# A change to a kernel

A Trainium2 kernel in Tile for eight cores. Each change is traced through the code before it is run; then its result is given, and at the end why.

## The inputs

From the reference program:

~~~python
kernel_name = 'mk_conv_seq_d2_conv_nchw512_r4_beae93'
~~~

The reference program's inputs, by name, type and shape, before any split over the cores:

~~~text
x: bfloat16 [16, 128, 32, 32]
L0_conv_norm_w: bfloat16 [128]
L0_conv_norm_b: bfloat16 [128]
L0_conv_qkv_w: bfloat16 [384, 128]
L0_conv_qkv_b: bfloat16 [384]
L0_conv_proj_w: bfloat16 [128, 128]
L0_conv_proj_b: bfloat16 [128]
L1_conv_norm1_w: bfloat16 [1, 128, 1, 1]
L1_conv_conv_w: bfloat16 [128, 128]
L1_conv_conv_b: bfloat16 [128]
L1_conv_norm2_w: bfloat16 [1, 128, 1, 1]
L1_conv_ffn_w1: bfloat16 [512, 128]
L1_conv_ffn_b1: bfloat16 [512]
L1_conv_ffn_w2: bfloat16 [128, 512]
L1_conv_ffn_b2: bfloat16 [128]
~~~

## The kernel

This version passes the check below.

~~~python
import concourse.bass as bass
import concourse.tile as tile
from concourse import mybir
from concourse.libnrt import (
    PhysicalAddress,
    get_dma_mask_from_physical,
    logical_to_physical_core_id,
)
F32 = mybir.dt.float32
BF16 = mybir.dt.bfloat16
I32 = mybir.dt.int32
ACTF = mybir.ActivationFunctionType
ALU = mybir.AluOpType
ET = mybir.EngineType
C = 128
L = 1024
NIMG = 2
BLOCKS = [(0, 0, 512), (0, 512, 512), (1, 0, 256), (1, 512, 512), (1, 256, 256)]
NB = len(BLOCKS)
NMID = 3
MCOLS = [sum(w for _, _, w in BLOCKS[:b]) for b in range(NMID + 1)]
PIECES = [[(c, 256) for c in range(0, w, 256)] for _, _, w in BLOCKS]
LAG = 2
UG = 3
TAIL = (
    "3A 0E 4V 4N 4O 3B 0e 4n 2E 3b 4L 0F 0S 3C 4l 0G 0T 1E 4R 2F 1e 3D 4r 1F 4A 3E 2S 1S 4B 4b 1G 3e 1T 4C 3F 3S 4D 3G 4E 4F 3T 4S"
)
WARM = (8, 1, 3)
MID_WARM = (6, 4)
WARM_COLS = {False: 768, True: 256}
SAFE = 82944.0
def input_shard_spec():
    return {"x": (("core_a", "core_b", "hbm"), None, None, None)}
def kernel(tc, ins, outs):
    nc = tc.nc
    ins = {k: v[tuple(slice(None) for _ in v.shape)] for k, v in ins.items()}
    out = outs[0][:, :, :, :]
    out_v = out.rearrange("(r i) c h w -> i c r (h w)", i=NIMG)
    x_v = ins["x"].rearrange("i c h w -> i c (h w)")
    from contextlib import ExitStack
    with ExitStack() as es:
        cst = es.enter_context(tc.tile_pool(name="cst", bufs=1))
        stg = es.enter_context(tc.tile_pool(name="stg", bufs=1))
        ppool = es.enter_context(tc.tile_pool(name="pp", bufs=6))
        wk = es.enter_context(tc.tile_pool(name="wk", bufs=2))
        wl = es.enter_context(tc.tile_pool(name="wl", bufs=1))
        fb = es.enter_context(tc.tile_pool(name="fb", bufs=2))
        ps_m = es.enter_context(
            tc.tile_pool(name="ps_m", bufs=2, space=bass.MemoryType.PSUM)
        )
        s_scope = es.enter_context(ExitStack())
        ps_s = s_scope.enter_context(
            tc.tile_pool(name="ps_s", bufs=2, space=bass.MemoryType.PSUM)
        )
        tail = {}
        def misc(shape=(C, 512), dt=F32):
            if tail:
                tail["n"] += 1
                if tail["n"] % 3 == 0:
                    return tail["t"].tile(list(shape), dt, name="misc", tag="t")
            return ps_m.tile(list(shape), dt, name="misc", tag="m")
        def stile():
            return ps_s.tile([C, UG * 512], F32, name="sps", tag="s")
        parts = [(b, k) for b in range(NB) for k in range(len(PIECES[b]))]
        sem_of = {p: a for a, p in enumerate(parts)}
        recv = {(b, k): stg.tile([C, 8, PIECES[b][k][1]], BF16, name=f"recv{b}{k}") for b, k in parts}
        ysb = {(b, k): stg.tile([C, PIECES[b][k][1]], BF16, name=f"ysb{b}{k}") for b, k in parts}
        cc = es.enter_context(
            tc.collective(
                replica_groups=[list(range(8))],
                shared_outs=[r[:] for r in recv.values()],
                sems=len(parts),
            )
        )
        ms = tc.manual_schedule(engines={ET.PE, ET.Activation, ET.DVE, ET.Pool})
        es.enter_context(ms)
        xs = [cst.tile([C, L], BF16, name=f"x{i}") for i in range(NIMG)]
        nc.sync.dma_start(out=xs[0][:, 0:512], in_=x_v[0, :, 0:512])
        nc.scalar.dma_start(out=xs[0][:, 512:1024], in_=x_v[0, :, 512:1024])
        qw_nat = cst.tile([C, 3, C], BF16, name="qw_nat")
        nc.sync.dma_start(
            out=qw_nat[:], in_=ins["L0_conv_qkv_w"].rearrange("(t p) c -> p t c", p=C)
        )
        NV = 11
        vecs = cst.tile([NV, C], BF16, name="vecs")
        vec_srcs = [
            ins["L0_conv_norm_w"],
            ins["L0_conv_norm_b"],
            ins["L0_conv_proj_b"],
            ins["L1_conv_conv_b"],
            ins["L1_conv_ffn_b2"],
            ins["L1_conv_norm1_w"].rearrange("a c h w -> (a c h w)"),
            ins["L1_conv_norm2_w"].rearrange("a c h w -> (a c h w)"),
        ]
        qb_row = cst.tile([1, 3 * C], BF16, name="qb_row")
        nc.scalar.dma_start(out=vecs[0:1, :], in_=vec_srcs[0][None, :])
        nc.sync.dma_start(out=vecs[1:2, :], in_=vec_srcs[1][None, :])
        nc.scalar.dma_start(out=qb_row[:], in_=ins["L0_conv_qkv_b"][None, :])
        nc.scalar.preload_act_table_set("exp_and_others")
        nc.sync.dma_start(out=xs[1][:], in_=x_v[1])
        for i in range(2, 7):
            nc.sync.dma_start(out=vecs[i : i + 1, :], in_=vec_srcs[i][None, :])
        nc.sync.dma_start(
            out=vecs[7:11, :], in_=ins["L1_conv_ffn_b1"].rearrange("(t c) -> t c", c=C)
        )
        pw_nat = cst.tile([C, C], BF16, name="pw_nat")
        nc.sync.dma_start(out=pw_nat[:], in_=ins["L0_conv_proj_w"])
        cw_nat = cst.tile([C, C], BF16, name="cw_nat")
        nc.sync.dma_start(out=cw_nat[:], in_=ins["L1_conv_conv_w"])
        w1_nat = cst.tile([C, 4, C], BF16, name="w1_nat")
        nc.sync.dma_start(
            out=w1_nat[:], in_=ins["L1_conv_ffn_w1"].rearrange("(t p) c -> p t c", p=C)
        )
        w2_nat = cst.tile([C, 4 * C], BF16, name="w2_nat")
        nc.sync.dma_start(out=w2_nat[:], in_=ins["L1_conv_ffn_w2"])
        ident = cst.tile([C, C], BF16, name="ident")
        identf = cst.tile([C, C], F32, name="identf")
        nc.gpsimd.memset(identf[:], 0.0)
        nc.gpsimd.affine_select(
            out=identf[:], in_=identf[:], compare_op=ALU.not_equal, fill=1.0, base=0,
            pattern=[[-1, C]], channel_multiplier=1,
        )
        neg_half = cst.tile([C, 8], F32, name="neg_half")
        nc.gpsimd.memset(neg_half[:], -0.5)
        vT = [[cst.tile([C, 4, 8, 32], BF16, name=f"vT{i}{h}") for h in range(2)] for i in range(NIMG)]
        pw_pad = cst.tile([C, 8, 32], BF16, name="pw_pad")
        mneg = cst.tile([C, 4, 4, 32], BF16, name="mneg")
        for h in range(2):
            nc.gpsimd.memset(vT[0][h][:, :, :, 16:32], 1.0)
        nc.gpsimd.memset(mneg[:], 0.0)
        nc.gpsimd.memset(pw_pad[:], 0.0)
        ones_b = cst.tile([C, C], BF16, name="ones_b")
        nc.vector.memset(ones_b[:], 1.0)
        junk = cst.tile([C, 512], BF16, name="junk")
        nc.vector.memset(junk[:], 0.0)
        mean_col = cst.tile([C, 1], BF16, name="mean_col")
        nc.vector.memset(mean_col[:], 1.0 / C)
        wqT = cst.tile([C, 8, 32], BF16, name="wqT")
        wkT = cst.tile([C, 8, 32], BF16, name="wkT")
        wvT = cst.tile([C, 8, 16], BF16, name="wvT")
        nc.vector.memset(wqT[:], 0.0)
        nc.vector.memset(wkT[:], 0.0)
        brow = cst.tile([1, 3, 8, 32], BF16, name="brow")
        nc.vector.memset(brow[:], 0.0)
        nc.vector.memset(brow[:, 1, :, 16:17], 1.0)
        nc.vector.tensor_copy(ident[:], identf[:])
        gsum = cst.tile([C, 32], F32, name="gsum")
        nc.vector.tensor_reduce(
            out=gsum[:], in_=identf[:].rearrange("p (g k) -> p g k", k=4),
            axis=mybir.AxisListType.X, op=ALU.add,
        )
        gmat = cst.tile([C, 32, 4], F32, name="gmat")
        nc.vector.tensor_scalar(
            out=gmat[:], in0=gsum[:, :, None].to_broadcast([C, 32, 4]),
            scalar1=0.25, scalar2=None, op0=ALU.mult,
        )
        hid = [[cst.tile([C, 512], BF16, name=f"hid{i}{h}") for h in range(2)] for i in range(NIMG)]
        qT = [
            [[cst.tile([C, 512], BF16, name=f"q{i}{g}{h}") for h in range(2)] for g in range(2)]
            for i in range(NIMG)
        ]
        kT = [
            [[cst.tile([C, 512], BF16, name=f"k{i}{g}{h}") for h in range(2)] for g in range(2)]
            for i in range(NIMG)
        ]
        vcol = cst.tile([C, NV], F32, name="vcol")
        bcol = cst.tile([C, 6], F32, name="bcol")
        bvb = cst.tile([C, 2], BF16, name="bvb")
        pbias = cst.tile([C, 1], F32, name="pbias")
        pwT = cst.tile([C, 2, C], BF16, name="pwT")
        cwT = cst.tile([C, C], BF16, name="cwT")
        w1T = cst.tile([C, 4 * C], BF16, name="w1T")
        w2T = cst.tile([C, 4, C], BF16, name="w2T")
        dsel = cst.tile([C, 4], BF16, name="dsel")
        hsel = cst.tile([C, 4], BF16, name="hsel")
        hselh = cst.tile([C, 4], F32, name="hselh")
        NW, NBB, PB, CB, B2, N1W, N2W, B1 = range(8)
        gnt = {}
        def gn_stats(i, h):
            if h == 0:
                gnt[i] = cst.tile([C, 2, 6], F32, name=f"bnst{i}")
            nc.vector.bn_stats(
                out=gnt[i][:, h, :], in_=xs[i][:, 512 * h : 512 * h + 512]
            )
        def gn_mm(i):
            st = gnt[i]
            mv = wk.tile([C, 2], F32, name="mv", tag="mv")
            nc.vector.bn_aggr(out=mv[:], in_=st[:].rearrange("p a b -> p (a b)"))
            nc.vector.scalar_tensor_tensor(
                out=mv[:, 1:2], in0=mv[:, 0:1], scalar=mv[:, 0:1], in1=mv[:, 1:2],
                op0=ALU.mult, op1=ALU.add,
            )
            gnt[i] = mv
        def gn_mm2(i):
            st2 = gnt[i]
            gps = misc((C, 2))
            nc.tensor.matmul(
                gps[:], lhsT=gmat[:].rearrange("p g k -> p (g k)"), rhs=st2[:],
                start=True, stop=True,
            )
            gm = wk.tile([C, 5], F32, name="gm", tag="gm")
            nc.vector.tensor_copy(gm[:, 0:1], gps[:, 0:1])
            nc.vector.tensor_scalar(
                out=gm[:, 2:3], in0=gps[:, 0:1], scalar1=-1.0, scalar2=None, op0=ALU.mult
            )
            nc.vector.tensor_scalar(
                out=gm[:, 1:2], in0=gps[:, 1:2], scalar1=1e-5, scalar2=None, op0=ALU.add
            )
            nc.vector.scalar_tensor_tensor(
                out=gm[:, 3:4], in0=gm[:, 0:1], scalar=gm[:, 2:3], in1=gm[:, 1:2],
                op0=ALU.mult, op1=ALU.add,
            )
            rs = wk.tile([C, 3], F32, name="rs", tag="rs")
            nc.gpsimd.tensor_tensor(
                out=rs[:, 0:1], in0=gm[:, 3:4], in1=neg_half[:, 0:1], op=ALU.pow
            )
            gnt[i] = (gm, rs)
        def gn_mw(i):
            gm, rs = gnt[i]
            nc.vector.tensor_tensor(
                out=gm[:, 4:5], in0=gm[:, 0:1], in1=vcol[:, NW : NW + 1], op=ALU.mult
            )
        def gn_scale(i):
            gm, rs = gnt[i]
            nc.vector.tensor_tensor(
                out=rs[:, 1:2], in0=rs[:, 0:1], in1=vcol[:, NW : NW + 1], op=ALU.mult
            )
            nc.vector.scalar_tensor_tensor(
                out=rs[:, 2:3], in0=rs[:, 0:1], scalar=gm[:, 4:5],
                in1=vcol[:, NBB : NBB + 1], op0=ALU.mult, op1=ALU.subtract,
            )
            for h in range(2):
                nc.vector.tensor_scalar(
                    out=hid[i][h][:],
                    in0=xs[i][:, 512 * h : 512 * h + 512],
                    scalar1=rs[:, 1:2], scalar2=rs[:, 2:3],
                    op0=ALU.mult, op1=ALU.subtract,
                )
                if (i, h) == (0, 0):
                    nc.vector.tensor_copy(bcol[:], sa[:, 128:134])
        def qk_mm(dst_ps, i, s, g, h):
            w = (wqT, wkT)[s]
            nc.tensor.matmul(
                dst_ps,
                lhsT=w[:, 4 * g : 4 * g + 4, :].rearrange("c h k -> c (h k)"),
                rhs=hid[i][h][:], start=True, stop=True,
            )
        def qk_evac(src_ps, i, s, g, h, act=False):
            dst = (qT, kT)[s][i][g][h][:]
            bias = bcol[:, 2 * s + g : 2 * s + g + 1]
            if act:
                nc.scalar.activation(out=dst, in_=src_ps, func=ACTF.Identity, bias=bias)
            else:
                nc.vector.tensor_scalar(
                    out=dst, in0=src_ps, scalar1=bias, scalar2=None, op0=ALU.add,
                )
        def warm_up(sp, cols):
            nc.tensor.matmul(
                sp[:, 0:cols], lhsT=ones_b[:], rhs=junk[:, 0:cols],
                start=True, stop=True,
            )
        wt = stile()
        for r in range(WARM[0]):
            warm_up(wt, 512)
        gn_stats(0, 0)
        gn_stats(0, 1)
        gn_mm(0)
        gn_mm2(0)
        warm_up(wt, 512)
        st = stile()
        tp = st[:, 0:192].bitcast(BF16)
        sa = st[:, 512:1024]
        vps = st[:, 1024:1040].bitcast(BF16)
        nc.tensor.transpose(vps[:, 0:2], vecs[0:2, :], ident[0:2, 0:2])
        for t in range(3):
            nc.tensor.transpose(tp[:, C * t : C * t + C], qw_nat[:, t, :], ident[:])
        tpv = tp.rearrange("c (h k) -> c h k", k=48)
        nc.vector.tensor_copy(vcol[:, 0:2], vps[:, 0:2])
        nc.vector.tensor_copy(wqT[:, :, 0:16], tpv[:, :, 0:16])
        gn_mw(0)
        nc.vector.tensor_copy(wkT[:, :, 0:16], tpv[:, :, 16:32])
        qbv = qb_row[:].rearrange("p (h s k) -> p s h k", s=3, k=16)
        nc.scalar.activation(out=brow[:, :, :, 0:16], in_=qbv, func=ACTF.Copy)
        for s in range(3):
            for g in range(2):
                nc.tensor.matmul(
                    sa[:, 128 + 2 * s + g : 128 + 2 * s + g + 1],
                    lhsT=brow[:, s, 4 * g : 4 * g + 4, :].rearrange("p h k -> p (h k)"),
                    rhs=ones_b[0:1, 0:1],
                    start=True, stop=True,
                )
        for r in range(WARM[1]):
            warm_up(wt, 512)
        gn_scale(0)
        sb = misc()
        sc = misc()
        qk_mm(sb[:], 0, 0, 0, 0)
        qk_mm(sc[:], 0, 1, 0, 0)
        for r in range(WARM[2]):
            warm_up(wt, 512)
        qk_evac(sb[:], 0, 0, 0, 0)
        qk_evac(sc[:], 0, 1, 0, 0, act=True)
        nc.vector.tensor_copy(wvT[:], tpv[:, :, 32:48])
        nc.vector.tensor_reduce(
            out=hselh[:], in_=identf[:].rearrange("p (j k) -> p j k", k=32),
            axis=mybir.AxisListType.X, op=ALU.add,
        )
        nc.vector.tensor_copy(hsel[:], hselh[:])
        nc.vector.tensor_copy(
            dsel[:], identf[:].rearrange("p (j k) -> p j k", k=32)[:, :, 16]
        )
        def f_qk(i, s, g, h):
            ps = misc()
            qk_mm(ps[:], i, s, g, h)
            qk_evac(ps[:], i, s, g, h)
        def f_v(i, half):
            ps = misc()
            for t in range(4):
                nc.tensor.matmul(
                    ps[:, 128 * t : 128 * t + 128],
                    lhsT=hid[i][half][:, 128 * t : 128 * t + 128],
                    rhs=wvT[:].rearrange("c h k -> c (h k)"),
                    start=True, stop=True,
                )
            nc.vector.tensor_copy(
                vT[i][half][:, :, :, 0:16],
                ps[:].rearrange("p (s h k) -> p s h k", s=4, h=8),
            )
        flag = [cst.tile([1, 1], I32, name=f"flag{i}") for i in range(3)]
        sqt = {}
        def f_square(i, s, g, h):
            src = (qT, kT)[s][i][g][h]
            t = wk.tile([C, 512], BF16, name="sq", tag=f"sq{s}{g}{h}", bufs=1)
            nc.vector.tensor_tensor(out=t[:], in0=src[:], in1=src[:], op=ALU.mult)
            sqt[(i, s, g, h)] = t
        kmax = [cst.tile([1, 1], F32, name=f"kmax{i}") for i in range(NIMG)]
        def f_norm(i, halves, keys):
            q = [(i, 0, g, h) for g in range(2) for h in halves]
            k = [(i, 1, g, h) for g in range(2) for h in range(2)] if keys else []
            mc = wk.tile([C, 2], BF16, name="mc", tag="mc")
            for tiles in [q + k] if len(q + k) < 7 else [q, k]:
                ps = misc((C, 16 * len(tiles)))
                for a, tl in enumerate(tiles):
                    for t in range(4):
                        nc.tensor.matmul(
                            ps[:, 16 * a + 4 * t : 16 * a + 4 * t + 4],
                            lhsT=sqt[tl][:, 128 * t : 128 * t + 128],
                            rhs=hsel[:], start=True, stop=True,
                        )
                for c, part in enumerate((q, k)):
                    if part and part[0] in tiles:
                        a = 16 * tiles.index(part[0])
                        nc.vector.tensor_reduce(
                            out=mc[:, c : c + 1], in_=ps[:, a : a + 16 * len(part)],
                            axis=mybir.AxisListType.X, op=ALU.max,
                        )
                if tiles is not k and len(q + k) > 6:
                    yield 1
            yield mc
        def f_flag2(fl, i, mc, keys):
            n = 1 + keys
            ps = misc((1, n, C))
            for s in range(n):
                nc.tensor.matmul(
                    ps[:, s, :], lhsT=mc[:, s : s + 1], rhs=ident[:],
                    start=True, stop=True,
                )
            m2 = wk.tile([1, 2], F32, name="m2", tag="m2")
            nc.vector.tensor_reduce(
                out=m2[:, 0:n], in_=ps[:], axis=mybir.AxisListType.X, op=ALU.max,
            )
            if keys:
                nc.vector.tensor_copy(kmax[i][:], m2[:, 1:2])
            nc.vector.tensor_scalar(
                out=fl[:], in0=m2[:, 0:1], scalar1=kmax[i][:], scalar2=SAFE,
                op0=ALU.mult, op1=ALU.is_le,
            )
        def gen_pro0():
            f_v(0, 0)
            yield 0
            f_qk(0, 1, 0, 1)
            yield 1
            f_qk(0, 0, 1, 0)
            f_square(0, 0, 0, 0)
            f_square(0, 1, 0, 0)
            yield 1
            f_qk(0, 1, 1, 0)
            f_square(0, 1, 0, 1)
            f_square(0, 0, 1, 0)
            yield 1
            f_qk(0, 1, 1, 1)
            f_square(0, 1, 1, 0)
            yield 1
            f_v(0, 1)
            f_square(0, 1, 1, 1)
            yield 1
            (mc,) = f_norm(0, [0], True)
            yield 1
            f_flag2(flag[0], 0, mc, True)
            yield 1
            f_qk(0, 0, 0, 1)
            yield 1
            f_qk(0, 0, 1, 1)
            f_square(0, 0, 0, 1)
            yield 1
            f_square(0, 0, 1, 1)
            yield 2
            (mc,) = f_norm(0, [1], False)
            yield 1
            f_flag2(flag[2], 0, mc, False)
        def gen_w():
            vp = misc((C, 16), BF16)
            nc.tensor.transpose(vp[:, 0:NV], vecs[0:NV, :], ident[0:NV, 0:NV])
            nc.vector.tensor_copy(vcol[:, 2:NV], vp[:, 2:NV])
            nc.vector.tensor_copy(
                pw_pad[:, :, 0:16], pw_nat[:].rearrange("o (h k) -> o h k", k=16)
            )
            yield 1
            pp = misc((C, 2, C), BF16)
            for g in range(2):
                nc.tensor.transpose(
                    pp[:, g, :],
                    pw_pad[:, 4 * g : 4 * g + 4, :].rearrange("o h k -> o (h k)"),
                    ident[:],
                )
            nc.vector.tensor_copy(pwT[:], pp[:])
            nc.vector.tensor_copy(bvb[:], bcol[:, 4:6])
            yield 2
            pb = misc((C, 1))
            for g in range(2):
                nc.tensor.matmul(
                    pb[:], lhsT=pwT[:, g, :], rhs=bvb[:, g : g + 1],
                    start=(g == 0), stop=(g == 1),
                )
            nc.vector.tensor_tensor(
                out=pbias[:], in0=pb[:], in1=vcol[:, PB : PB + 1], op=ALU.add
            )
            yield 1
            cp = misc((C, C), BF16)
            nc.tensor.transpose(cp[:], cw_nat[:], ident[:])
            nc.vector.tensor_copy(cwT[:], cp[:])
            yield 1
            wp = misc((C, 4, C), BF16)
            for t in range(4):
                nc.tensor.transpose(wp[:, t, :], w1_nat[:, t, :], ident[:])
            nc.vector.tensor_scalar(
                out=w1T[:], in0=wp[:].rearrange("c t h -> c (t h)"),
                scalar1=vcol[:, N2W : N2W + 1], scalar2=None, op0=ALU.mult,
            )
            yield 1
            wp2 = misc((C, 4, C), BF16)
            for t in range(4):
                nc.tensor.transpose(wp2[:, t, :], w2_nat[:, C * t : C * t + C], ident[:])
            nc.vector.tensor_copy(w2T[:], wp2[:])
        def gen_img1():
            for h in range(2):
                nc.gpsimd.memset(vT[1][h][:, :, :, 16:32], 1.0)
            gn_stats(1, 0)
            gn_stats(1, 1)
            yield 1
            gn_mm(1)
            yield 1
            gn_mm2(1)
            yield 2
            gn_mw(1)
            gn_scale(1)
            yield 2
            for g in range(2):
                for s in range(2):
                    for h in range(2):
                        f_qk(1, s, g, h)
                        yield 1
                        f_square(1, s, g, h)
                f_v(1, g)
                yield 1
            yield 1
            for mc in f_norm(1, [0, 1], True):
                yield 1
            f_flag2(flag[1], 1, mc, True)
        def put_max(i, parts, sp):
            for g, hf in parts:
                mxs = fb.tile([C, 4, 4, 2], F32, name="mxs", tag="mxs")
                for j in range(4):
                    rows = slice(32 * j, 32 * j + 32)
                    for tt in range(4):
                        for h in range(2):
                            nc.tensor.matmul(
                                sp[:], lhsT=qT[i][g][hf][rows, 128 * tt : 128 * tt + 128],
                                rhs=kT[i][g][h][rows, :], start=True, stop=True,
                            )
                            nc.vector.tensor_reduce(
                                out=mxs[:, tt, j, h : h + 1], in_=sp[:],
                                axis=mybir.AxisListType.X, op=ALU.max,
                            )
                nc.vector.tensor_reduce(
                    out=mneg[:, :, :, 16], in_=mxs[:], axis=mybir.AxisListType.X,
                    op=ALU.max,
                )
                nc.vector.tensor_scalar(
                    out=mneg[:, :, :, 16], in0=mneg[:, :, :, 16], scalar1=-1.0,
                    scalar2=None, op0=ALU.mult,
                )
                for tt in range(4):
                    nc.tensor.matmul(
                        sp[:, 128 * tt : 128 * tt + 128],
                        lhsT=mneg[:, tt].rearrange("p h k -> p (h k)"),
                        rhs=ident[:], start=True, stop=True,
                    )
                qs = qT[i][g][hf][:]
                nc.vector.tensor_tensor(out=qs, in0=sp[:], in1=qs, op=ALU.add)
        def unless_safe(fl, engines):
            safe = nc.values_load(
                fl[:], engines=engines, min_val=0, max_val=1,
                skip_runtime_bounds_check_because="result of a comparison",
            )
            return tc.If(safe == 0, preferred_fallthrough_block=False)
        an_t = {}
        def gen_norm(b, g, pv):
            w = BLOCKS[b][2]
            nt = w // C
            pvs = wk.tile([C, 512], BF16, name="pvs", tag="pvs")
            nc.vector.tensor_copy(pvs[:, 0:w], pv[:, 0:w])
            yield -1
            dps = misc((C, 4, 4))
            for t in range(nt):
                nc.tensor.matmul(
                    dps[:, t, :], lhsT=pvs[:, C * t : C * t + C], rhs=dsel[:],
                    start=True, stop=True,
                )
            rt = wk.tile([C, 4, 4], F32, name="rt", tag="rt")
            nc.vector.reciprocal(rt[:, 0:nt], dps[:, 0:nt])
            rx = wk.tile([C, 4, 4, 32], BF16, name="rx", tag="rx")
            nc.gpsimd.tensor_copy(
                rx[:, 0:nt], rt[:, 0:nt, :, None].to_broadcast([C, nt, 4, 32])
            )
            yield 1
            rb = misc()
            for t in range(nt):
                nc.tensor.matmul(
                    rb[:, C * t : C * t + C],
                    lhsT=rx[:, t].rearrange("p j k -> p (j k)"),
                    rhs=ident[:], start=True, stop=True,
                )
            an = wk.tile([C, 512], BF16, name=f"an{g}", tag=f"an{g}")
            nc.vector.tensor_tensor(
                out=an[:, 0:w], in0=pvs[:, 0:w], in1=rb[:, 0:w], op=ALU.mult
            )
            an_t[(b, g)] = an
            if g == 1:
                yield 1
        def rms(b, src, nm, wcol=None):
            w = BLOCKS[b][2]
            nt = w // C
            sq = wk.tile([C, 512], BF16, name="rsq", tag="rsq")
            yield "cut"
            nc.vector.tensor_tensor(out=sq[:, 0:w], in0=src[:], in1=src[:], op=ALU.mult)
            yield -2
            mp = misc((C, 4))
            for t in range(nt):
                nc.tensor.matmul(
                    mp[:, t : t + 1], lhsT=sq[:, C * t : C * t + C], rhs=mean_col[:],
                    start=True, stop=True,
                )
            me = wk.tile([C, 4], F32, name="me", tag="me")
            nc.vector.tensor_scalar(
                out=me[:, 0:nt], in0=mp[:, 0:nt], scalar1=1e-8, scalar2=None, op0=ALU.add
            )
            rr = wk.tile([C, 4], BF16, name="rr", tag="rr")
            nc.gpsimd.tensor_tensor(
                out=rr[:, 0:nt], in0=me[:, 0:nt], in1=neg_half[:, 0:nt], op=ALU.pow
            )
            yield 1
            rb = misc()
            for t in range(nt):
                nc.tensor.matmul(
                    rb[:, C * t : C * t + C],
                    lhsT=rr[:, t : t + 1].to_broadcast([C, C]),
                    rhs=ident[:], start=True, stop=True,
                )
            if nm == "a" and b < NMID:
                xn = mid_x[:, MCOLS[b] : MCOLS[b] + w]
            else:
                xn = wl.tile([C, w], BF16, name=f"xn{nm}{b}")
            if wcol is None:
                nc.vector.tensor_tensor(out=xn[:], in0=src[:], in1=rb[:, 0:w], op=ALU.mult)
            else:
                nc.vector.scalar_tensor_tensor(
                    out=xn[:], in0=src[:], scalar=wcol, in1=rb[:, 0:w],
                    op0=ALU.mult, op1=ALU.mult,
                )
            rms_out[(b, nm)] = xn
        rms_out = {}
        mid_x = wl.tile([C, MCOLS[NMID]], BF16, name="mid_x")
        mid_h = wl.tile([C, MCOLS[NMID]], BF16, name="mid_h")
        def gen_l1(b):
            i, t0, w = BLOCKS[b]
            pp = misc()
            for g in range(2):
                nc.tensor.matmul(
                    pp[:, 0:w], lhsT=pwT[:, g, :], rhs=an_t[(b, g)][:, 0:w],
                    start=(g == 0), stop=(g == 1),
                )
            x1 = wl.tile([C, w], F32, name=f"x1{b}")
            nc.vector.scalar_tensor_tensor(
                out=x1[:], in0=pp[:, 0:w], scalar=pbias[:], in1=xs[i][:, t0 : t0 + w],
                op0=ALU.add, op1=ALU.add,
            )
            yield from rms(b, x1, "a", vcol[:, N1W : N1W + 1])
            yield "gate"
            if b < NMID:
                h1 = mid_h[:, MCOLS[b] : MCOLS[b] + w]
                if b == 0:
                    nc.scalar.activation(out=mid_h[:], in_=mid_x[:], func=ACTF.Gelu)
            else:
                h1 = wl.tile([C, w], BF16, name=f"h1{b}")
                nc.scalar.activation(
                    out=h1[:], in_=rms_out[(b, "a")][:], func=ACTF.Gelu
                )
            yield 1
            cp = misc()
            if b < 2:
                for _ in range(MID_WARM[b]):
                    warm_up(cp, 512)
            nc.tensor.matmul(cp[:, 0:w], lhsT=cwT[:], rhs=h1[:], start=True, stop=True)
            x2 = wl.tile([C, w], F32, name=f"x2{b}")
            nc.vector.scalar_tensor_tensor(
                out=x2[:], in0=cp[:, 0:w], scalar=vcol[:, CB : CB + 1], in1=x1[:],
                op0=ALU.add, op1=ALU.add,
            )
            yield from rms(b, x2, "b")
            yield "gate"
            xn2 = rms_out[(b, "b")]
            h2 = wl.tile([C, 4, w], BF16, name=f"h2{b}")
            per = 1024 // w
            for t0_ in range(0, 4, per):
                fp = tail["e"].tile([C, 1024], F32, name="fp", tag="e")
                for t in range(per):
                    nc.tensor.matmul(
                        fp[:, w * t : w * t + w],
                        lhsT=w1T[:, C * (t0_ + t) : C * (t0_ + t) + C],
                        rhs=xn2[:], start=True, stop=True,
                    )
                for t in range(per):
                    nc.scalar.activation(
                        out=h2[:, t0_ + t, :], in_=fp[:, w * t : w * t + w],
                        func=ACTF.Gelu, bias=vcol[:, B1 + t0_ + t : B1 + t0_ + t + 1],
                    )
                if t0_ + per < 4:
                    yield "cut"
            yield 2
            for k, (c0, cw) in enumerate(PIECES[b]):
                yp = misc()
                for t in range(4):
                    nc.tensor.matmul(
                        yp[:, 0:cw], lhsT=w2T[:, t, :], rhs=h2[:, t, c0 : c0 + cw],
                        start=(t == 0), stop=(t == 3),
                    )
                nc.vector.scalar_tensor_tensor(
                    out=ysb[b, k][:], in0=yp[:, 0:cw], scalar=vcol[:, B2 : B2 + 1],
                    in1=x2[:, c0 : c0 + cw], op0=ALU.add, op1=ALU.add,
                )
                yield 0
                send(b, k)
                if k + 1 < len(PIECES[b]):
                    yield 0
        def send(b, k):
            i, t0, _ = BLOCKS[b]
            c0, cw = PIECES[b][k]
            cols = slice(t0 + c0, t0 + c0 + cw)
            mine, got, sem = ysb[b, k], recv[b, k], cc.sems[sem_of[b, k]]
            for arm in tc.SwitchCoreId([ET.Pool, ET.SP]):
                rank = arm.logical % 8
                base = arm.logical - rank
                phys = [
                    logical_to_physical_core_id(base + r, arm.node_id_4)
                    for r in range(8)
                ]
                me = arm.pa.phys
                if rank == 0:
                    cc.wait_entry_barrier(synchronizes=[got[:]])
                    nc.sync.dma_start(out=out_v[i, :, 0, cols], in_=mine[:])
                    total = sum(
                        get_dma_mask_from_physical(phys[r], me).bit_count()
                        for r in range(1, 8)
                    )
                    cc.wait_inc(sem, total, acquire=[got[:]])
                    nc.sync.dma_start(out=out_v[i, :, 1:8, cols], in_=got[:, 1:8, :])
                else:
                    pa = PhysicalAddress.from_phys(phys[0], node_id=arm.node_id_4)
                    cc.remote_dma(
                        got[:, rank, :], mine[:],
                        remote_sem=sem, pid=pa.pnc, routing_id=pa.rid,
                        dma_engine_mask=get_dma_mask_from_physical(me, phys[0]),
                    )
        units = [
            (b, g, sg, j)
            for b in range(NB) for g in range(2)
            for sg in range(8 * BLOCKS[b][2] // 512) for j in range(4)
        ]
        cuts = list(range(0, 32, UG)) + list(range(32, len(units) + UG, UG))
        groups = [units[a:z] for a, z in zip(cuts[:-1], cuts[1:])]
        NS = len(groups)
        ptiles = {}
        pvt = {}
        last_step = {}
        for n, grp in enumerate(groups):
            for u in grp:
                last_step[u[0]] = n
        def s_unit(dst, unit):
            b, g, sg, j = unit
            i, t0, w = BLOCKS[b]
            for k in range(512 // w):
                st = sg * (512 // w) + k
                nc.tensor.matmul(
                    dst[:, w * k : w * k + w],
                    lhsT=kT[i][g][st // 4][
                        32 * j : 32 * j + 32, 128 * (st % 4) : 128 * (st % 4) + 128
                    ],
                    rhs=qT[i][g][t0 // 512][32 * j : 32 * j + 32, t0 % 512 : t0 % 512 + w],
                    start=True, stop=True,
                )
        def exp_act(dst, src):
            nc.scalar.activation(out=dst, in_=src, func=ACTF.Exp, scale=0.25)
        def emit_s(n, warm=0):
            sp = stile()
            for c in range(0, warm, 512):
                warm_up(sp[:, c:], min(512, warm - c))
            for u, unit in enumerate(groups[n]):
                s_unit(sp[:, 512 * u : 512 * u + 512], unit)
            pt = ppool.tile([C, UG * 512], BF16, name="pt", tag="pt")
            w = 512 * len(groups[n])
            exp_act(pt[:, 0:w], sp[:, 0:w])
            return pt
        def redo_s(n, pt, sp):
            for u, unit in enumerate(groups[n]):
                s_unit(sp, unit)
                exp_act(pt[:, 512 * u : 512 * u + 512], sp[:])
        def emit_pv(n, pt):
            for u, (b, g, sg, j) in enumerate(groups[n]):
                i, t0, w = BLOCKS[b]
                if (b, g) not in pvt:
                    pvt[(b, g)] = misc()
                pv = pvt[(b, g)]
                for k in range(512 // w):
                    st = sg * (512 // w) + k
                    nc.tensor.matmul(
                        pv[32 * j : 32 * j + 32, 0:w],
                        lhsT=vT[i][st // 4][:, st % 4, 4 * g + j, :],
                        rhs=pt[:, 512 * u + w * k : 512 * u + w * k + w],
                        start=(st == 0), stop=(st == 7),
                        skip_group_check=True,
                    )
                    if (st, j) == (7, 3):
                        post.append((b, g, pv))
        post = []
        fill = {}
        gated = {}
        def add(name, gen, n, prio):
            fill[name] = [gen, n, prio, False]
        def run(name, n):
            f = fill[name]
            r = next(f[0], "end")
            if r == "cut" and not tail:
                r = next(f[0], "end")
            if r == "end":
                del fill[name]
            elif r == "gate":
                gated[name] = fill.pop(name)
            else:
                f[1] = n + (0 if r == "cut" else abs(r))
                f[3] = r != "cut" and r < 0
            return r
        def open_gate(name, n):
            f = gated.pop(name)
            f[1] = n
            f[2] = 1 + name
            fill[name] = f
        def chain(b, g, pv):
            yield from gen_norm(b, g, pv)
            if g == 1:
                yield from gen_l1(b)
        def do_post(n):
            while post:
                b, g, pv = post.pop(0)
                name = b if g == 1 else (b, 0)
                add(name, chain(b, g, pv), n, -1)
                run(name, n)
                if g == 1:
                    fill[name][2] = 5 + b if b < NMID else -2
        def fillers(n, k):
            big = False
            for _ in range(k):
                ready = [(f[2], f[1], nm) for nm, f in fill.items() if f[1] <= n and not f[3]]
                if not ready:
                    break
                nm = min(ready, key=lambda r: r[0:2])[2]
                big = big or nm in ("pro0", "i1") or isinstance(nm, int)
                run(nm, n)
            return big
        def light(n):
            opens = any(u[0:2] not in pvt for u in groups[n - LAG])
            ready = [(f[2], f[1], nm) for nm, f in fill.items() if f[1] <= n and f[3]]
            if ready and not opens:
                run(min(ready, key=lambda r: r[0:2])[2], n)
        IF0 = 8
        QUIET = (IF0, 15, 41, 46)
        G1 = 42
        MID = 62
        add("pro0", gen_pro0(), 0, -2)
        heavy = False
        for n in range(NS):
            ptiles[n] = emit_s(
                n, warm=0 if n in (0, G1 + 1, G1 + 6) else WARM_COLS[heavy]
            )
            heavy = False
            if n > IF0:
                light(n)
            if n >= LAG:
                emit_pv(n - LAG, ptiles.pop(n - LAG))
            if n == IF0:
                with unless_safe(flag[0], [ET.PE, ET.DVE, ET.Activation]):
                    sp = misc()
                    put_max(0, [(0, 0), (1, 0)], sp)
                    for r in range(n + 1):
                        if r in ptiles:
                            redo_s(r, ptiles[r], sp)
                        else:
                            pt = fb.tile([C, UG * 512], BF16, name="rpt", tag="rpt")
                            redo_s(r, pt, sp)
                            emit_pv(r, pt)
            if n == 16:
                with unless_safe(flag[2], [ET.PE, ET.DVE]):
                    put_max(0, [(0, 1), (1, 1)], misc())
            if n == G1:
                assert "i1" not in fill, "i1"
                with unless_safe(flag[1], [ET.PE, ET.DVE]):
                    put_max(1, [(0, 0), (0, 1)], misc())
            if n == G1 + 5:
                with unless_safe(flag[1], [ET.PE, ET.DVE]):
                    put_max(1, [(1, 0), (1, 1)], misc())
            nb = len(post)
            do_post(n)
            if not nb and n not in QUIET:
                heavy = fillers(n, 2 if n in (0, NS - 1) else 1)
            if n == 9:
                add("w", gen_w(), n, 0)
            if n == 10:
                add("i1", gen_img1(), n, -0.5)
            if n == MID:
                assert sorted(gated) == list(range(NMID)), (gated, fill)
                for nm in range(NMID):
                    open_gate(nm, n)
                    run(nm, n)
                    fill[nm][1] = NS
            if n == MID + 2:
                for nm in (0, 1):
                    run(nm, n)
                    fill[nm][1] = n + 1 + 2 * nm
                fill[2][1] = n + 1
        emit_pv(NS - 2, ptiles.pop(NS - 2))
        s_scope.close()
        tail["e"] = es.enter_context(
            tc.tile_pool(name="ps_e", bufs=2, space=bass.MemoryType.PSUM)
        )
        tail["t"] = es.enter_context(
            tc.tile_pool(name="ps_t", bufs=1, space=bass.MemoryType.PSUM)
        )
        tail["n"] = 0
        wt = tail["t"].tile([C, 512], F32, name="wt", tag="w")
        assert not fill, fill
        for tok in TAIL.split():
            if tok[0] == "W":
                for _ in range(int(tok[1:])):
                    warm_up(wt, 512)
                continue
            b = int(tok[0])
            if tok[1] == "V":
                emit_pv(NS - 1, ptiles.pop(NS - 1))
                continue
            if tok[1] == "N":
                do_post(NS)
                continue
            if b in gated:
                open_gate(b, NS)
            run(b, NS)
        assert not fill and not gated, (list(fill), list(gated))
~~~

## The check

Each version is built for the chip and then run in the instruction-level simulator with its race detector on. The run must end, and the outputs must be finite and agree with the reference within bounds. A version can fail by a data race, a semaphore race, a deadlock, NaN or inf, wrong values, a read of memory that it has not written, or a refusal by the build. The simulator fills memory that was never written with NaN and refuses most reads of bytes that still belong to an earlier tile. Tile gives a tile its slot at its first write; tiles of one tag take their slots in the order in which the code first writes them, while other ready work may be reordered; a deadlock over slots is found when the kernel is built. The race detector takes semaphore waits and drains, with what follows from them, as order. Queue order serves between TensorE's matmuls and transposes, except in the row-tile case below; on another engine it does not order a compute instruction's write after an earlier compute instruction's read, whatever the distance. It also counts as data races, when nothing orders them, two engines on one PSUM bank and 32-partition quadrant, reads included; two matmuls from different row tiles of one tiling mode into one bank and quadrant; and two Pool instructions in which different Q7 cores both read or both write the same 16 partitions, the cores being counted from each operand's start partition. A wait on an engine's compute instruction covers its earlier compute instructions. Most reads of SBUF or PSUM bytes last written under another tensor's name are refused, padding included.

## Change 1, to the kernel above

~~~diff
--- before.py
+++ after.py
@@ -23,10 +23,10 @@
 LAG = 2
 UG = 3
 TAIL = (
-    "3A 0E 4V 4N 4O 3B 0e 4n 2E 3b 4L 0F 0S 3C 4l 0G 0T 1E 4R 2F 1e 3D 4r 1F 4A 3E 2S 1S 4B 4b 1G 3e 1T 4C 3F 3S 4D 3G 4E 4F 3T 4S"
+    "3r 4V 3A 4N 1E 4O 3B 1e 4n 3b 0E 4L 1F 0e 1S 3C 4l 1G 2E 1T 4R 0F 3D 4r 2F 0S 4A 2S 3E 4B 4b 0G 3e 0T 4C 3F 4D 3S 3G 4E 3T 4F 4S"
 )
 WARM = (8, 1, 3)
-MID_WARM = (6, 4)
+MID_WARM = (3, 4)
 WARM_COLS = {False: 768, True: 256}
 SAFE = 82944.0
 def input_shard_spec():
@@ -541,7 +541,7 @@
                     lhsT=rx[:, t].rearrange("p j k -> p (j k)"),
                     rhs=ident[:], start=True, stop=True,
                 )
-            an = wk.tile([C, 512], BF16, name=f"an{g}", tag=f"an{g}")
+            an = wk.tile([C, 512], BF16, name=f"an{g}", tag=f"an{g}", bufs=4)
             nc.vector.tensor_tensor(
                 out=an[:, 0:w], in0=pvs[:, 0:w], in1=rb[:, 0:w], op=ALU.mult
             )
@@ -773,7 +773,7 @@
         def open_gate(name, n):
             f = gated.pop(name)
             f[1] = n
-            f[2] = 1 + name
+            f[2] = name - 9
             fill[name] = f
         def chain(b, g, pv):
             yield from gen_norm(b, g, pv)
@@ -786,26 +786,27 @@
                 add(name, chain(b, g, pv), n, -1)
                 run(name, n)
                 if g == 1:
-                    fill[name][2] = 5 + b if b < NMID else -2
+                    fill[name][2] = 5 + b if b < 2 else -2
         def fillers(n, k):
-            big = False
+            big, none = False, True
             for _ in range(k):
-                ready = [(f[2], f[1], nm) for nm, f in fill.items() if f[1] <= n and not f[3]]
+                ready = [(f[2], f[1], nm) for nm, f in fill.items() if f[1] <= n]
                 if not ready:
                     break
                 nm = min(ready, key=lambda r: r[0:2])[2]
                 big = big or nm in ("pro0", "i1") or isinstance(nm, int)
                 run(nm, n)
-            return big
+                none = False
+            return none, big
         def light(n):
             opens = any(u[0:2] not in pvt for u in groups[n - LAG])
             ready = [(f[2], f[1], nm) for nm, f in fill.items() if f[1] <= n and f[3]]
             if ready and not opens:
                 run(min(ready, key=lambda r: r[0:2])[2], n)
         IF0 = 8
-        QUIET = (IF0, 15, 41, 46)
+        QUIET = (IF0, 15, 16, 41, 46, 47)
         G1 = 42
-        MID = 62
+        MID = 70
         add("pro0", gen_pro0(), 0, -2)
         heavy = False
         for n in range(NS):
@@ -813,7 +814,7 @@
                 n, warm=0 if n in (0, G1 + 1, G1 + 6) else WARM_COLS[heavy]
             )
             heavy = False
-            if n > IF0:
+            if n > IF0 and idle:
                 light(n)
             if n >= LAG:
                 emit_pv(n - LAG, ptiles.pop(n - LAG))
@@ -838,10 +839,10 @@
             if n == G1 + 5:
                 with unless_safe(flag[1], [ET.PE, ET.DVE]):
                     put_max(1, [(1, 0), (1, 1)], misc())
-            nb = len(post)
+            idle = not post
             do_post(n)
-            if not nb and n not in QUIET:
-                heavy = fillers(n, 2 if n in (0, NS - 1) else 1)
+            if idle and n not in QUIET:
+                idle, heavy = fillers(n, 2 if n in (0, NS - 1) else 1)
             if n == 9:
                 add("w", gen_w(), n, 0)
             if n == 10:
@@ -867,7 +868,7 @@
         )
         tail["n"] = 0
         wt = tail["t"].tile([C, 512], F32, name="wt", tag="w")
-        assert not fill, fill
+        assert sorted(fill) == [3], fill
         for tok in TAIL.split():
             if tok[0] == "W":
                 for _ in range(int(tok[1:])):
~~~

### Trace

1. The diff, in order.
- `TAIL`: new order of tokens (chains 0 to 4, PSUM tags m/t/e, eight sends).
- `MID_WARM`: three warm-ups into block 0's `cp`.
- `an0`/`an1`: 2 to 4 slots of 1024 B.
- `open_gate`: priority `name - 9`.
- `do_post`: block 2's chain gets priority -2.
- `fillers`: may take entries whose `f[3]` is set, and returns a pair.
- `QUIET` gains 16 and 47; `MID` becomes 70.
- `light` runs only if `idle`; the assertion before the tail wants `[3]`.

2. Groups. Units number 64+64+32+64+32 = 256. The cuts 0..30 and 32..257 give 11+75 groups, so NS = 86. For units from 32 on, the group is 11+(u-32)//3. Last units 31, 63, 95, 127, 143, 159, 191, 223, 239, 255 fall in groups 10, 21, 32, 42, 48, 53, 64, 74, 80, 85. With LAG 2, posts come at n = 12, 23, 34, 44, 50, 55, 66, 76, 82, and in the tail.

3. Is `idle` bound when first read? `n > IF0 and idle` reads it first at n=9, and n=0 sets it. The pair return is unpacked correctly.

4. Early trips. pro0: n=0 twice, 1 to 7, 9, 10 (yield 2), 13, 14 (flag[2]). The flag[2] branch is at 16, so it is written in time. The queries with h=1 are made at 7 and 9 and the first group to read them is 21. Chain (0,0): pvs at 12; n=15 is quiet, so light runs at 16 (dps, rx); fillers at 17 writes `an`. i1 runs at 11, 18, 19, 21, then 24 to 33. w runs at 20 (vcol) and 22 (pwT). Name 0 is posted at 23 with priority 5, and (1,0) at 34 with steps at 35 and 36. i1 continues at 37 (bare yield), 38 and 39 (norms), 40 (flag[1], end).

5. Does `assert "i1" not in fill` hold at G1 = 42? i1 ended at 40, so yes. Image 1's keys, queries and vT date from 24 to 33 and the first group to read them is 43 (unit 128). The `sq` tags have one slot each: image 0's last reads are at 13, image 1's first writes from 25.

6. Middle trips. At 42 light takes chain 0 (dps) and the filler takes w (pbias). 43: cwT. 44: chain 1 posted. 45: w1T. 46 is quiet. 47: light takes chain 1. 48: w2T, w ends. 49: chain 0 `an`. 50: (2,0) posted; 51 and 52 finish it. 53: chain 0 x1 and rsq. 54: chain 1 `an`. 55: chain 2 posted at -2; 56, 57, 58 bring it to rsq. 59: chain 0 mp. 60 and 61: chain 2 mp, then xn and gate. 62: chain 0 gates. 63: chain 1 x1, rsq (ready 65). 64: nothing. 65: light, mp. 66: (3,0) posted; 67 and 68 finish it. 69: chain 1 gates.

7. At n=70, `sorted(gated) == list(range(NMID))` sees 0, 1, 2. The Gelu over all of `mid_x` follows the writes of its three slices at 61, 62 and 69. pbias (42) precedes its first use (53), and cwT (43) precedes n=72.

8. Slots. an0 holds (0,0) from 17 to 53, (1,0) from 36 to 63 and (2,0) from 52 to 58. Three are live at 52, which two slots could not hold; `bufs=4` covers it. an1 peaks at two.

9. pvs has two slots. At 44 (1,1) is written while (0,1)'s last reader comes only at 49. Does this close a cycle? (1,0) was last read at 36, so one slot is free. Slots come from a free pool, not by rotation. The code before the change, run by hand, also writes (1,1) at 44 with (0,1) read at 45, which agrees. At 50 (1,1) is live and (0,1) gone; at 55 (1,1) ended at 54 and (2,0) at 52.

10. rx: (0,1) 42 to 49, (1,1) 47 to 54, (2,0) 51 to 52, (2,1) from 56; never three. rsq: chain 0 53 to 59, chain 2 58 to 60, chain 1 63 to 65; never three. rr: chain 0 59 to 62 beside chain 2 60 to 61. Fine.

11. After MID. All three chains are parked at NS. At 72 chains 0 and 1 run cp, x2, rsq, filling both rsq slots, and become ready at 73 and 75; chain 2 is ready at 73. Does chain 2's rsq at 73 need a third slot? At 72 fillers found nothing, so idle is true. Light at 73 issues chain 0's mp (`opens` is false: units 212-214 are (3,1), opened in group 64), and only then does the filler run chain 2. The read precedes the third write.

12. 74: chain 0 gates. 75: chain 1 mp. 76: chain 3 posted. 77: chain 1 gates. 78 and 79: chain 2 mp, gate. 80, 81: chain 3 dps, `an`. 82: (4,0) posted. 83: chain 3 x1, rsq (ready 85). 84: (4,0) dps. 85 with k=2: chain 3 mp, then (4,0) ends. `sorted(fill) == [3]` holds.

13. Tail tokens against the yields. Chain 3: r (xn, gate), A, B (cut), b, C, D (gate), E (cut), e, F, S, G, T: end. Chain 4: V, N (pvs), O, n, L, l, R, r (gate), A, B, b, C, D (gate), E (w=256, per=4, no cut), F, S: end. Chains 0 and 1: E, e, F, S, G, T. Chain 2: E, F, S. Every generator ends, so the final assertion holds. `3r` comes before `3A`, and `4V` before `4N`.

14. PSUM. In the loop ps_m holds 2 banks and ps_s 6; in the tail m 2, e 4, t and w 1 each: 8. Each `misc` tile apart from pv is evacuated in its own step. (4,1)'s pv lives until `4N`; in between `3r` takes one misc (counter 1, tag m), the other slot. Each `fp` is read by its activations in its own step.

15. The three warm-ups in block 0's `cp` are start/stop matmuls into that tile, then overwritten by `start=True`. All are full-row TensorE writes in queue order, so no row-tile conflict arises.

16. Sends now go 1,0; 1,1; 0,0; 2; 0,1; 3,0; 3,1; 4. Each part has its own semaphore, recv and ysb; all ranks use the same order. Each send follows its ysb write. No circular wait on SP appears.

17. Space: growth is 2 tags x 2 slots x 1024 B = 4 KiB. A rough sum (cst 47, stg 36, pp 18, wk 24, wl 45, fb 6 KiB) is about 176 of 208 KiB.

18. Weighing. All four scheduling assertions hold. The riskiest new order is chain 2's rsq at 73, closed by `if n > IF0 and idle: light(n)` running chain 0 first; next is three live an0 tiles, closed by `bufs=4`. A pass is forecast.

Verdict before the run: it passes the check (chance of passing: 92 in 100).

### Result

The version passed the check.

## Why change 1 passed

A near version deadlocked:

~~~text
concourse.bass_interp.DeadlockException: Deadlock detected!
Tile an0_1902 (needed by I-1903, InstTensorTensor from kernel.py::545) is waiting for a slot of tag 'an0' (without tag= or offset=, a tile's tag is its name) of pool 'wk' (bufs=2); all of that tag's slots are held by an0_1275, an0_979.
Tile misc_1920 (needed by I-1921, InstMatmult from kernel.py::599) is waiting for a slot of tag 'm' of pool 'ps_m' (bufs=2); all of that tag's slots are held by misc_1851, misc_1899.
If the tiles on a line above must be live at the same time, raise bufs= for their tag or give some of them another tag.
[cut]
~~~

From that version to this one:

~~~diff
--- before.py
+++ after.py
@@ -542,5 +542,5 @@
                     rhs=ident[:], start=True, stop=True,
                 )
-            an = wk.tile([C, 512], BF16, name=f"an{g}", tag=f"an{g}")
+            an = wk.tile([C, 512], BF16, name=f"an{g}", tag=f"an{g}", bufs=4)
             nc.vector.tensor_tensor(
                 out=an[:, 0:w], in0=pvs[:, 0:w], in1=rb[:, 0:w], op=ALU.mult
~~~

The tight place is tag `an0` of pool `wk`. A chain writes `an` for g=0 in `gen_norm`, but its only reader is the `pp` matmul at the start of `gen_l1(b)`, which the code emits when the whole block's chain advances. Counted by hand, (0,0) is written at n=17 and read at 53, (1,0) is written at 36 and read at 63, and (2,0) is written at 52 and read at 58. At 52 three tiles are live. `bufs=4` on the `an` tile gives each its own slot; `an1` peaks at two.

The near version differs only in that argument and has two slots. Its message says `an0_1902`, needed by I-1903, an InstTensorTensor, waits while `an0_1275` and `an0_979` hold all slots; these are likely (2,0), (1,0) and (0,0). The slot of (0,0) is freed only by chain 0's `pp` matmul, which the code emits one trip later, at 53. The second line shows why that matmul cannot run while the tensor_tensor waits: line 599 is the `pp` matmul of `gen_l1`, and its tile `misc_1920` waits on `misc_1899`, likely the `rb` that I-1903 reads, and `misc_1851`, likely the open `pv` of (2,1). I-1903 needs the `an0` slot that `pp` would free, and `pp` needs the `m` slot that I-1903 would free, so neither can move.

The deciding rule comes from the check's text: a tile takes its slot at its first write, and tiles of one tag are first written in code order. The message shows the two waits that close the circle.

On a chip. No chip run of this version is shown, and a pass in the simulator leaves that open.

The trace in hindsight. Step 8 decided it: three `an0` tiles live at 52, against two slots without `bufs=4`. The near version's message confirms that count. Recounted and right: 86 groups, the posts at 12 to 82, the gates at 61, 62 and 69, chain 2's `rsq` at 73 after chain 0's `mp`, and `fill` holding only 3 at the end. Step 18 called the `rsq` order riskier than `an0`; the near version broke at `an0`, and no run shows a version without the light call at 73. Step 17 is a rough sum, and the build's acceptance settles it. Step 9's free pool is a statement about the builder; the pass agrees with it.

To carry over. When a schedule change lets a later block's chain pass an earlier one, list for each tag the first write and last read of every tile in code order. Compare the most that are live at once with `bufs=`.
